# Deeper score look-ahead in the attention phase: a third score bank, five probability places, and two banks for maxima and shifts

A Trainium2 kernel in raw Bass, reviewed for correctness before it was run.

## The reference

~~~python
import numpy as np
import jax
import jax.numpy as jnp
def _softmax(x, axis=-1):
    return jax.nn.softmax(x, axis=axis)
def _gelu(x):
    return jax.nn.gelu(x, approximate=True)
def _silu(x):
    return jax.nn.silu(x)
def _sigmoid(x):
    return jax.nn.sigmoid(x)
def _layernorm(x, axis=-1, eps=1e-5):
    m = jnp.mean(x, axis=axis, keepdims=True)
    v = jnp.var(x, axis=axis, keepdims=True)
    return (x - m) / jnp.sqrt(v + eps)
def _scatter_add(tgt, idx, src, axis=0):
    return tgt.at[idx].add(src)
def _segment_sum(src, seg, n):
    return jax.ops.segment_sum(src, seg, n)
kernel_name = 'mk_conv_preact_d1_conv_nhwc1024_a5e183'
def setup_inputs(seed: int = 0):
    np.random.seed(seed)
    _w = jnp.asarray
    def _rec_inputs():
        import jax
        import jax.numpy as jnp
        _gk = jax.random.key(seed)
        x = -0.0002928 + 1 * jax.random.normal(jax.random.fold_in(_gk, 1), (2, 16, 128, 1024), jnp.float32)
        return x
    x = _rec_inputs()
    def _L0_conv_setup():
        import jax, jax.numpy as jnp
        import numpy as np
        EMBED_DIM = 1024
        NUM_HEADS = 16
        LB_HEADS = 8
        LA_HEADS = 8
        HEAD_DIM = EMBED_DIM // NUM_HEADS
        def _masked_attention(xf, Wq, Wk, Wv, lookahead):
            q = jnp.einsum('bnd,hed->bhne', xf, Wq)
            k = jnp.einsum('bnd,hed->bhne', xf, Wk)
            v = jnp.einsum('bnd,hed->bhne', xf, Wv)
            scale = 1.0 / jnp.sqrt(jnp.asarray(q.shape[-1], q.dtype))
            s = jnp.einsum('bhqe,bhke->bhqk', q, k) * scale
            n = s.shape[-1]
            i = jnp.arange(n)
            mask = i[:, None] <= i[None, :] if lookahead else i[:, None] >= i[None, :]
            s = jnp.where(mask, s, jnp.finfo(s.dtype).min)
            p = jax.nn.softmax(s, axis=-1)
            return jnp.einsum('bhqk,bhke->bhqe', p, v)
        key = jax.random.key(seed)
        ks = jax.random.split(key, 8)
        B, T, F, D = (2, 16, 128, EMBED_DIM)
        def xavier(k, shape):
            fan_out, fan_in = (shape[-2], shape[-1])
            lim = float(np.sqrt(6.0 / (fan_in + fan_out)))
            return jax.random.uniform(k, shape, jnp.float32, -lim, lim)
        return {'x': jax.random.normal(ks[0], (B, T, F, D), jnp.float32), 'Wq_lb': xavier(ks[1], (LB_HEADS, HEAD_DIM, D)), 'Wk_lb': xavier(ks[2], (LB_HEADS, HEAD_DIM, D)), 'Wv_lb': xavier(ks[3], (LB_HEADS, HEAD_DIM, D)), 'Wq_la': xavier(ks[4], (LA_HEADS, HEAD_DIM, D)), 'Wk_la': xavier(ks[5], (LA_HEADS, HEAD_DIM, D)), 'Wv_la': xavier(ks[6], (LA_HEADS, HEAD_DIM, D)), 'Wo': xavier(ks[7], (D, D))}
    _L0_conv_all = _L0_conv_setup()
    _L0_conv_in = {k: v for k, v in _L0_conv_all.items() if k in ('Wq_lb', 'Wk_lb', 'Wv_lb', 'Wq_la', 'Wk_la', 'Wv_la', 'Wo', )}
    del _L0_conv_all
    return {
        "x": x,
        "L0_conv_Wq_lb": _L0_conv_in["Wq_lb"],
        "L0_conv_Wk_lb": _L0_conv_in["Wk_lb"],
        "L0_conv_Wv_lb": _L0_conv_in["Wv_lb"],
        "L0_conv_Wq_la": _L0_conv_in["Wq_la"],
        "L0_conv_Wk_la": _L0_conv_in["Wk_la"],
        "L0_conv_Wv_la": _L0_conv_in["Wv_la"],
        "L0_conv_Wo": _L0_conv_in["Wo"],
    }
def reference(x, L0_conv_Wq_lb, L0_conv_Wk_lb, L0_conv_Wv_lb, L0_conv_Wq_la, L0_conv_Wk_la, L0_conv_Wv_la, L0_conv_Wo):
    import jax
    import jax.numpy as jnp
    def _L0_conv_ref(x, Wq_lb, Wk_lb, Wv_lb, Wq_la, Wk_la, Wv_la, Wo):
        import jax, jax.numpy as jnp
        import numpy as np
        EMBED_DIM = 1024
        NUM_HEADS = 16
        LB_HEADS = 8
        LA_HEADS = 8
        HEAD_DIM = EMBED_DIM // NUM_HEADS
        def _masked_attention(xf, Wq, Wk, Wv, lookahead):
            q = jnp.einsum('bnd,hed->bhne', xf, Wq)
            k = jnp.einsum('bnd,hed->bhne', xf, Wk)
            v = jnp.einsum('bnd,hed->bhne', xf, Wv)
            scale = 1.0 / jnp.sqrt(jnp.asarray(q.shape[-1], q.dtype))
            s = jnp.einsum('bhqe,bhke->bhqk', q, k) * scale
            n = s.shape[-1]
            i = jnp.arange(n)
            mask = i[:, None] <= i[None, :] if lookahead else i[:, None] >= i[None, :]
            s = jnp.where(mask, s, jnp.finfo(s.dtype).min)
            p = jax.nn.softmax(s, axis=-1)
            return jnp.einsum('bhqk,bhke->bhqe', p, v)
        B, T, F, D = x.shape
        xf = x.reshape(B, T * F, D)
        o_lb = _masked_attention(xf, Wq_lb, Wk_lb, Wv_lb, lookahead=False)
        o_la = _masked_attention(xf, Wq_la, Wk_la, Wv_la, lookahead=True)
        o = jnp.concatenate([o_lb, o_la], axis=1)
        o = o.reshape(B, T * F, D)
        out = jnp.einsum('bnd,od->bno', o, Wo)
        return out.reshape(B, T, F, D)
    def _gn(v, G=32, eps=1e-5):
        B_, H_, W_, C_ = v.shape
        g = v.reshape(B_, H_, W_, G, C_ // G)
        m = jnp.mean(g, axis=(1, 2, 4), keepdims=True)
        s = jnp.var(g, axis=(1, 2, 4), keepdims=True)
        return ((g - m) / jnp.sqrt(s + eps)).reshape(v.shape)
    def _ln_c(v, eps=1e-6):
        m = jnp.mean(v, axis=-1, keepdims=True)
        s = jnp.var(v, axis=-1, keepdims=True)
        return (v - m) / jnp.sqrt(s + eps)
    def _ln_t(v, eps=1e-5):
        m = jnp.mean(v, axis=-1, keepdims=True)
        s = jnp.var(v, axis=-1, keepdims=True)
        return (v - m) / jnp.sqrt(s + eps)
    def _to_tokens(v):
        B_, H_, W_, C_ = v.shape
        return v.reshape(B_, H_ * W_, C_)
    def _from_tokens(t, like):
        return t.reshape(like.shape)
    x = x + _L0_conv_ref(_gn(x), L0_conv_Wq_lb, L0_conv_Wk_lb, L0_conv_Wv_lb, L0_conv_Wq_la, L0_conv_Wk_la, L0_conv_Wv_la, L0_conv_Wo)
    return x
_drawn_inputs = setup_inputs
def setup_inputs(seed=0):
    import zlib
    import numpy as np
    out = dict(_drawn_inputs(seed))
    spreads = {}
    factors = {}
    for name, (base, spread) in spreads.items():
        noise = np.random.default_rng([zlib.crc32(name.encode()), seed]).standard_normal(out[name].shape)
        drawn = base * np.exp(spread * noise) if base else spread * noise
        out[name] = jnp.asarray(drawn.astype(out[name].dtype))
    for name, factor in factors.items():
        out[name] = (out[name] * factor).astype(out[name].dtype)
    return out
~~~

## The kernel before

This version passed the check below.

Parts that the change does not touch are left out, as marked.

~~~python
from contextlib import ExitStack
import concourse.bass as bass
from concourse import mybir
F32 = mybir.dt.float32
F32R = mybir.dt.float32r
BF16 = mybir.dt.bfloat16
ALU = mybir.AluOpType
ACT = mybir.ActivationFunctionType
AX = mybir.AxisListType
P = 128
B = 2
T = 2048
D = 1024
E = 64
HEADS = 8
KINDS = 2
LB, LA = 0, 1
G_HEADS = KINDS * B * HEADS
NC = D // P
NQ = 512
GROUP = 32
GN_EPS = 1e-5
SCALE = float(E) ** -0.5
MASKED = -1.0e30
def reached(eng, sem, value):
    if isinstance(value, int) and value <= 0:
        return
    eng.wait_ge(sem, value)
BLOCKS = 16
PAIR_BLOCKS = 8
V_RAWS = 4
TOK = T // P
V_TILES = PAIR_BLOCKS * (T // NQ)
TILES_KIND = V_TILES + TOK
HALF = T // 2
X_UNITS = 2 * NC
X_SLOTS = 4
X_PLACES = 12
FIRST_ORDER = (0, 1, 4, 5, 2, 3, 6, 7)
def project(nc, xT, wqk, wv, qk_h, qk_l, v_h, v_l):
    with ExitStack() as ctx:
        def sb(name, shape, dt=F32):
            return ctx.enter_context(nc.sbuf_tensor(name, shape, dt))
        def sem(name):
            return ctx.enter_context(nc.semaphore(name))
# ... lines 46 to 64 left out
        with nc.sbuf_tensor("x_first", [P, X_PLACES - X_SLOTS, HALF], F32) as x_first:
# ... lines 66 to 68 left out
        bank = [ctx.enter_context(nc.psum_tensor(f"proj{n}", [P, NQ], F32)) for n in range(8)]
# ... lines 70 to 106 left out
        def raw(b, kind, n):
            return 2 + (b * KINDS + kind) * PAIR_BLOCKS + n
        def unit(b, h):
            return (h // 2, h % 2) if b == 0 else (h % NC, h // NC)
        def columns(half):
            return slice(half * HALF, (half + 1) * HALF)
        def place(b, h):
            return h % X_PLACES if b == 0 else h % X_SLOTS
        def staged(n):
# ... lines 116 to 129 left out
        def _(sp):
# ... lines 131 to 133 left out
            def load_x(b, again, h):
# ... lines 135 to 142 left out
                c, half = unit(b, h)
                sp.dma_start(staged(place(b, h)), xT[b, c][:, columns(half)]).then_inc(x_loaded[place(b, h)], 16)
            def load_v(b, kind):
                for k in range(V_RAWS):
# ... lines 147 to 152 left out
                    sp.dma_start(xs[:, k, :], wv[kind, k]).then_inc(v_loaded[k], 16)
            def store(high, low, t, n):
                slot = t % 2
                for dst, stage, done, stored in ((high, stage_h, out_high, stored_h), (low, stage_l, out_low, stored_l)):
                    sp.wait_ge(done, n + 1)
                    sp.dma_start(dst, stage[:, slot, :].bitcast(F32)).then_inc(stored[slot], 16)
            def load_later(b, kind, n):
# ... lines 160 to 205 left out
            for s in (*stored_h, *stored_l):
                sp.wait_ge(s, 16 * (B * KINDS * TILES_KIND // 2))
        def low_x(eng, b, h, done):
            c, half = unit(b, h)
            eng.wait_ge(x_high, b * X_UNITS + h + 1)
            eng.tensor_tensor(xl[:, c, columns(half)], staged(place(b, h)), xh[:, c, columns(half)].bitcast(F32),
                              ALU.subtract).then_inc(done, 1)
        @block.gpsimd
        def _(pool):
# ... lines 215 to 219 left out
        def _(pe):
# ... lines 221 to 266 left out
            for b in range(B):
                for kind in range(KINDS):
# ... lines 269 to 288 left out
                    for t in range(TOK):
# ... lines 290 to 304 left out
                        last.then_inc(tile_done, 1)
        def split_block(eng, high, u, r, freed):
            reached(eng, tile_done, freed)
            if high:
# ... lines 309 to 311 left out
            else:
                eng.wait_ge(w_high, r + 1)
                eng.tensor_tensor(wl[:, u, :, :], w_raw[:, :].rearrange("p (c e) -> p c e", c=NC),
                                  wh[:, u, :, :].bitcast(F32), ALU.subtract).then_inc(w_low, 1)
        def split_v(eng, high, b, kind):
            reached(eng, tile_done, tile(b, kind, 0))
            for k in range(V_RAWS):
# ... lines 319 to 326 left out
                else:
                    eng.wait_ge(v_high, r * V_RAWS + k + 1)
                    eng.tensor_tensor(vl[:, cs, :], src, vh[:, cs, :].bitcast(F32),
                                      ALU.subtract).then_inc(v_low, 1)
        def high_out(eng, t, n):
            slot = t % 2
            eng.wait_ge(tile_done, n + 1)
            reached(eng, stored_h[slot], n // 2 * 16)
            reached(eng, out_low, n - 1)
            eng.activation(stage_h[:, slot, :], bank[t % 8][:, :], ACT.Copy).then_inc(out_high, 1)
        def low_out(eng, t, n):
            slot = t % 2
            eng.wait_ge(out_high, n + 1)
            reached(eng, stored_l[slot], n // 2 * 16)
            eng.tensor_tensor(stage_l[:, slot, :], bank[t % 8][:, :], stage_h[:, slot, :].bitcast(F32),
                              ALU.subtract).then_inc(out_low, 1)
        def weights_and_tiles(eng, high, b, between):
            part_out = high_out if high else low_out
            for kind in range(KINDS):
# ... lines 346 to 366 left out
        AGAIN = {8: (0, 1), 9: (2, 3), 11: (4, 5), 12: (6, 7)}
        @block.scalar
        def _(act):
            def high_x(b, h):
                c, half = unit(b, h)
                if b == 0 and half == 0:
                    act.wait_ge(x_normal, c + 1)
                elif b == 0:
                    act.wait_ge(x_normal_act, c + 1)
                else:
                    act.wait_ge(x_normal, NC + h + 1)
                    act.wait_ge(tile_done, tile(0, LA, V_TILES + (half + 1) * TOK // 2))
                nc.scalar.activation(xh[:, c, columns(half)], staged(place(b, h)), ACT.Copy).then_inc(x_high, 1)
            def root(k, chunks):
                act.wait_ge(var_ready, k + 1)
                nc.scalar.activation(deviation[:, chunks], group_var[:, chunks],
                                     ACT.Sqrt).then_inc(deviation_ready, 1)
# ... lines 384 to 395 left out
            for c in range(NC):
                root(c, slice(c, c + 1))
                act.wait_ge(offset_ready, c + 1)
                n = place(0, 2 * c + 1)
                nc.scalar.activation(staged(n), staged(n), ACT.Identity, bias=offset[:, c:c + 1],
# ... lines 401 to 406 left out
        def _(dve):
# ... lines 408 to 419 left out
            def centred(k, chunks):
                dve.wait_ge(mean_summed, k + 1)
                nc.vector.tensor_copy(group_mean[:, chunks], bank[7][:, chunks]).then_inc(dve_step, 1)
                dve.wait_ge(dve_step, 4 * k + 1)
                nc.vector.tensor_tensor(centre[:, chunks], channel[:, chunks, 0], group_mean[:, chunks],
                                        ALU.subtract).then_inc(dve_step, 1)
                dve.wait_ge(dve_step, 4 * k + 2)
                nc.vector.tensor_tensor(square[:, chunks], centre[:, chunks], centre[:, chunks],
# ... lines 428 to 435 left out
            def inverted(k, chunks):
                dve.wait_ge(deviation_ready, k + 1)
                nc.vector.reciprocal(inverse[:, chunks], deviation[:, chunks]).then_inc(dve_step, 1)
                dve.wait_ge(dve_step, 4 * k + 4)
            def normal_x(b, h):
# ... lines 441 to 443 left out
                nc.vector.tensor_scalar(staged(n), staged(n), group_mean[:, c:c + 1], inverse[:, c:c + 1],
                                        ALU.subtract, ALU.mult).then_inc(x_normal, 1)
            def between_first(kind, at, t):
                if kind == LB and at == "before":
# ... lines 448 to 465 left out
            def between_second(kind, at, t):
                if at == "first" and t < 2:
                    for h in range(X_UNITS - 8 + 4 * t, X_UNITS - 4 + 4 * t):
                        if t:
                            normal_x(1, h)
                        if h % 2:
                            low_x(dve, 1, h, x_low_dve)
            nc.vector.memset(average[:, :], 0.0).then_inc(average_ready, 1)
            dve.wait_ge(average_ready, 1)
            for k in range(P // GROUP):
                part = slice(k * GROUP, (k + 1) * GROUP)
                nc.vector.memset(average[part, part], 1.0 / GROUP).then_inc(average_ready, 1)
            for h in range(2):
                count_x(0, h)
# ... lines 480 to 482 left out
            for c in range(NC):
                chunk = slice(c, c + 1)
                centred(c, chunk)
                if c + 1 < NC:
                    count_x(0, 2 * c + 2)
                variance(c, chunk)
                if c + 1 < NC:
                    count_x(0, 2 * c + 3)
                inverted(c, chunk)
                nc.vector.tensor_scalar(offset[:, chunk], group_mean[:, chunk], inverse[:, chunk], -1.0,
                                        ALU.mult, ALU.mult).then_inc(offset_ready, 1)
                normal_x(0, 2 * c)
                if c + 1 < NC:
                    gather(c + 1, slice(c + 1, c + 2), 2 * c + 4)
            weights_and_tiles(dve, False, 0, between_first)
            weights_and_tiles(dve, False, 1, between_second)
STAGES = T // NQ
S_TILES = 40
M_UNITS = 40
AHEAD = 3
M_AHEAD = 23
PAIRS = G_HEADS // 2
RR = T // 16
JP = 8
OP_PIECES = 24
DIAGONAL_SLOT = {2: 4, 3: 17, 0: 22, 1: 30}
SHIFT_SLOT = {2: 6, 3: 19, 0: 24, 1: 32}
LEAVE_SLOT = {3: 0, 0: 7, 1: 12, 2: 24}
DIVIDE_SLOT = {3: 1, 0: 9, 1: 14, 2: 26}
ROUND_SLOT = {("high", 0): 4, ("high", 1): 5, ("low", 0): 6, ("low", 1): 7}
OP_SLOT = {n: (9, 23)[n // 12] + n % 12 for n in range(OP_PIECES)}
ADD_SLOT = {0: 21, 1: 35}
LOAD_TILE = (2, 5, 8, 11, 15)
LOW_DVE = (3,)
LOW_POOL = (0, 1, 2)
WO_UNITS = 16
WO_SLOT = {w: 12 + 3 * w // 2 for w in range(WO_UNITS)}
HIGH_DVE = ()
def score_tile(kind, t):
    s = 0
    while t >= 4 * (s + 1):
        t -= 4 * (s + 1)
        s += 1
    over = t - 4 * s
    qb, j = (s, t) if kind == LB else (STAGES - 1 - s, TOK - 1 - t)
# ... lines 528 to 545 left out
def slots(has_next, has_before):
    plan = []
    for t in range(S_TILES):
# ... lines 549 to 559 left out
        for s, at in LEAVE_SLOT.items():
            if at == t and (has_before or s < 3):
                plan.append(("leave", False, s))
        for (part, half), at in ROUND_SLOT.items():
            if at == t and has_before:
                plan.append(("round " + part, False, half))
        for n, at in OP_SLOT.items():
            if at == t and has_before:
# ... lines 568 to 576 left out
def prologue():
    return ([("max", False, n) for n in range(4)] + [("diagonal", False, 0), ("shift", False, 0)]
            + [("max", False, n) for n in range(4, 12)] + [("diagonal", False, 1),
               ("shift", False, 1)]
            + [("max", False, n) for n in range(12, M_AHEAD)]
            + [("scores", False, t) for t in range(AHEAD)])
def attend(nc, x_res, wo, qk_h, qk_l, v_h, v_l, out):
    with ExitStack() as ctx:
        def sb(name, shape, dt=F32):
            return ctx.enter_context(nc.sbuf_tensor(name, shape, dt))
        def sem(name):
            return ctx.enter_context(nc.semaphore(name))
        q1 = sb("q1", [P, 2, T], F32R)
        q2 = sb("q2", [P, 2, T], F32R)
        k1 = sb("k1", [P, 2, T], F32R)
        k2 = sb("k2", [P, 2, T], F32R)
        VC = 3 * E + 1
        v = sb("v", [P, 2, TOK, VC], F32R)
        probs = sb("probs", [P, 4, NQ])
        p_high = sb("p_high", [P, 4, NQ], F32R)
        p_low = sb("p_low", [P, 4, NQ], F32R)
        acc_s = sb("acc_s", [P, NQ])
        inv_c = sb("inv_c", [E, NQ // 32])
        inv = sb("inv", [E, NQ])
        o_full = sb("o_full", [P, JP, RR])
        o_high = sb("o_high", [P, JP, RR], F32R)
        o_low = sb("o_low", [P, JP, RR], F32R)
        wo_h = sb("wo_h", [P, JP, D], F32R)
        wo_l = sb("wo_l", [P, JP, D], F32R)
        res = sb("res", [P, 2, NQ])
        part_max = sb("part_max", [P, 2, 4, 4])
        minus_max = sb("minus_max", [P, 2, 4], F32R)
        eye = sb("eye", [P, P], F32R)
        diagonal = sb("diagonal", [P, 4, P], F32R)
        below = sb("below", [P, P], F32R)
        beyond = sb("beyond", [P, P], F32R)
        def bank(name):
            return ctx.enter_context(nc.psum_tensor(name, [P, NQ], F32))
        scores = [bank(f"scores{n}") for n in range(2)]
        turning = [bank(f"turning{n}") for n in range(3)]
        acc = [bank(f"acc{n}") for n in range(2)]
        rows_bank = bank("rows")
        first_loaded = [sem(f"first_loaded{p}") for p in range(2)]
        second_loaded = [sem(f"second_loaded{p}") for p in range(2)]
        v_loaded = [sem(f"v_loaded{p}") for p in range(2)]
        wo_loaded = [sem(f"wo_loaded{n}") for n in range(2)]
        wo_high = sem("wo_high")
        wo_split = sem("wo_split")
        res_loaded = [sem(f"res_loaded{n}") for n in range(2)]
        cleared = sem("cleared")
        eye_made = sem("eye_made")
        consts = sem("consts")
        max_scored = sem("max_scored")
        max_masked = sem("max_masked")
        max_read = sem("max_read")
        max_ready = sem("max_ready")
        diagonal_made = sem("diagonal_made")
        row_ready = sem("row_ready")
        shift_ready = sem("shift_ready")
        scored = sem("scored")
        score_masked = sem("score_masked")
        exp_done = sem("exp_done")
        high_act = sem("high_act")
        high_dve = sem("high_dve")
        low_pool = sem("low_pool")
        low_dve = sem("low_dve")
        weighed = sem("weighed")
        acc_copied = sem("acc_copied")
        divide_step = sem("divide_step")
# ... lines 646 to 656 left out
        def heads(eng, do):
# ... lines 658 to 667 left out
                        else:
                            do(step, kind, i, p, n)
            pairs(eng, pair)
            for step in ("leave", "invert", "spread", "divide"):
                do(step, LA, PAIRS, 0, 3)
            for part, half in ROUND_SLOT:
                do("round " + part, None, PAIRS, 0, half)
            for half in range(2):
                for n in range(12 * half, 12 * half + 12):
                    do("project", None, PAIRS, 0, n)
                do("add", None, PAIRS, 0, half)
        places = {}
        def take_place(step, kind, i, p, n):
            if step in ("max", "shift"):
                places[step, 2 * i + p, n] = len(places)
        heads(None, take_place)
        taken_by = list(places)
        def turn_bank(step, i, p, n):
            return turning[places[step, 2 * i + p, n] % 3]
        def wait_turn(eng, step, i, p, n):
            place = places[step, 2 * i + p, n]
            if place >= 3:
                before, head, unit = taken_by[place - 3]
                if before == "max":
                    eng.wait_ge(max_read, head * M_UNITS + unit + 1)
                else:
                    eng.wait_ge(shift_ready, head * STAGES + unit + 1)
        def count(i, p, per_head, n):
            return i * (2 * per_head) + (p * per_head + n)
        def taken(members, n):
            return n // 4 * len(members) + sum(m <= n % 4 for m in members)
        HIGH_ACT = tuple(m for m in range(4) if m not in HIGH_DVE)
        def wait_one(eng, sem, members, i, p, n):
            reached(eng, sem, count(i, p, S_TILES // 4 * len(members), taken(members, n)))
        def wait_high(eng, i, p, n):
            if n % 4 in HIGH_DVE:
                wait_one(eng, high_dve, HIGH_DVE, i, p, n)
            else:
                wait_one(eng, high_act, HIGH_ACT, i, p, n)
        def wait_low(eng, i, p, n):
            if n % 4 in LOW_DVE:
                wait_one(eng, low_dve, LOW_DVE, i, p, n)
            else:
                wait_one(eng, low_pool, LOW_POOL, i, p, n)
        def low_part(eng, done, kind, i, p, n):
            part = slice(0, score_tile(kind, n % S_TILES)[5])
            wait_high(eng, i, p, n)
            reached(eng, weighed, count(i, p, S_TILES, n - 3))
            eng.tensor_tensor(p_low[:, n % 4, part], probs[:, n % 4, part],
                              p_high[:, n % 4, part].bitcast(F32), ALU.subtract).then_inc(done, 1)
        def first_head(i, p):
            return isinstance(i, int) and (i, p) == (0, 0)
        def put_diagonal(eng, i, p, n):
            eng.wait_ge(max_ready, count(i, p, STAGES, n + 1))
            reached(eng, row_ready, count(i, p, STAGES, n))
            eng.tensor_tensor(diagonal[:, :, :],
                              eye[:, :].bitcast(F32).rearrange("p (a q) -> p a q", a=1).broadcast_to([P, 4, P]),
                              minus_max[:, n % 2, :].rearrange("p (r a) -> p r a", a=1)
                              .bitcast(F32).broadcast_to([P, 4, P]), ALU.mult).then_inc(diagonal_made, 1)
        block = ctx.enter_context(nc.Block())
        @block.sync
        def _(sp):
            def load_head(i, p, kind, during=None):
                row = i + kind * PAIRS // 2
                def at(tile):
                    if during is not None:
                        sp.wait_ge(weighed, count(*during, S_TILES, tile))
                for dst, loaded, kept, key, tile in (
                        (q1[0:E], first_loaded, qk_h, False, LOAD_TILE[0]), (k1[0:E], first_loaded, qk_h, True, None),
# ... lines 737 to 741 left out
                    sp.dma_start(dst[:, p, :].bitcast(F32), src).then_inc(loaded[p], 16)
                for cols, kept, tile in ((slice(0, E), v_h, LOAD_TILE[3]), (slice(2 * E, 3 * E), v_l, LOAD_TILE[4])):
                    at(tile)
                    sp.dma_start(v[:, p, :, cols].bitcast(F32),
                                 kept[bass.ds(2 * i + p, 1)].rearrange("a p t e -> (a p) t e")).then_inc(v_loaded[p], 16)
            def residual(g, half):
                reached(sp, stored[half], g * 16)
                sp.dma_start(res[:, half, :], x_res[bass.ds(g, 1)].rearrange("a p d -> (a p) d")
                             [:, half * NQ:(half + 1) * NQ]).then_inc(res_loaded[half], 16)
# ... lines 751 to 780 left out
        def _(pool):
            nc.gpsimd.memset(probs[:, 0, 0 * P:1 * P], 0.0).then_inc(eye_made, 1)
            nc.gpsimd.memset(probs[:, 0, 1 * P:2 * P], 0.0).then_inc(eye_made, 1)
            nc.gpsimd.memset(probs[:, 0, 2 * P:3 * P], 0.0).then_inc(eye_made, 1)
            pool.wait_ge(eye_made, 3)
            nc.gpsimd.affine_select(out=probs[:, 0, 0 * P:1 * P], in_=probs[:, 0, 0 * P:1 * P], compare_op=ALU.not_equal, fill=1.0,
                                    base=0, pattern=[[-1, P]], channel_multiplier=1).then_inc(eye_made, 1)
            nc.gpsimd.affine_select(out=probs[:, 0, 1 * P:2 * P], in_=probs[:, 0, 1 * P:2 * P], compare_op=ALU.is_ge, fill=MASKED,
                                    base=0, pattern=[[1, P]], channel_multiplier=-1).then_inc(consts, 1)
            nc.gpsimd.affine_select(out=probs[:, 0, 2 * P:3 * P], in_=probs[:, 0, 2 * P:3 * P], compare_op=ALU.is_ge, fill=MASKED,
                                    base=0, pattern=[[-1, P]], channel_multiplier=1).then_inc(consts, 1)
            pool.wait_ge(consts, 2)
# ... lines 793 to 802 left out
            def do(step, kind, i, p, n):
                if step == "scores" and n % 4 in LOW_POOL:
                    low_part(pool, low_pool, kind, i, p, n)
            heads(pool, do)
        @block.scalar
        def _(act):
            def do(step, kind, i, p, n):
                if step == "shift":
                    act.wait_ge(row_ready, count(i, p, STAGES, n + 1))
                    qb = n if kind == LB else STAGES - 1 - n
                    nc.scalar.activation(q2[E:E + 1, p, qb * NQ:(qb + 1) * NQ],
                                         turn_bank("shift", i, p, n)[E:E + 1, :],
                                         ACT.Copy).then_inc(shift_ready, 1)
                elif step == "scores":
                    s, at, _, _, _, cols, square = score_tile(kind, n)
                    if square is None:
                        act.wait_ge(scored, count(i, p, S_TILES, n + 1))
                    else:
                        act.wait_ge(score_masked, count(i, p, 4 * STAGES, at + 1))
                    wait_low(act, i, p, n - 4)
                    nc.scalar.activation(probs[:, n % 4, 0:cols], scores[n % 2][:, 0:cols], ACT.Exp,
                                         scale=SCALE).then_inc(exp_done, 1)
                    if n % 4 in HIGH_ACT:
                        reached(act, weighed, count(i, p, S_TILES, n - 3))
                        nc.scalar.activation(p_high[:, n % 4, 0:cols], scores[n % 2][:, 0:cols], ACT.Exp,
                                             scale=SCALE).then_inc(high_act, 1)
                elif step == "leave":
                    tiles = -1 if n == 3 else 2 * (n + 1) * (n + 2) - 1
                    act.wait_ge(weighed, count(i, p, S_TILES, tiles + 1))
                    reached(act, o_ready, count(i, p, STAGES, -1 if n == 3 else n))
                    nc.scalar.activation(acc_s[:, :].rearrange("p (a j r) -> p a j r", a=2, j=JP),
                                         acc[n % 2][:, :].rearrange("p (r j a) -> p a j r", j=JP, a=2),
                                         ACT.Copy).then_inc(acc_copied, 1)
                elif step == "weights":
                    act.wait_ge(wo_loaded[n % 2], 16 * (n // 2 + 1))
                    nc.scalar.activation(wo_h[:, n // 2, (n % 2) * NQ:(n % 2 + 1) * NQ], res[:, n % 2, :],
                                         ACT.Copy).then_inc(wo_high, 1)
                elif step == "round high":
                    act.wait_ge(o_ready, count(i, p, STAGES, 0))
                    reached(act, projected, count(i, p, 2, -2))
                    js = slice(n * JP // 2, (n + 1) * JP // 2)
                    nc.scalar.activation(o_high[:, js, :], o_full[:, js, :], ACT.Copy).then_inc(o_high_ready, 1)
            heads(act, do)
        @block.vector
        def _(dve):
            dve.wait_ge(eye_made, 4)
            dve.wait_ge(consts, 2)
            for n, made in enumerate((eye, below, beyond)):
                nc.vector.tensor_copy(made[:, :], probs[:, 0, n * P:(n + 1) * P]).then_inc(consts, 1)
            dve.wait_ge(consts, 5)
            def divided(i, p, n):
                return count(i, p, 3 * STAGES, 3 * n) if n < 3 else count(i, p, 3 * STAGES, -3)
            def div_kind(kind, i, p, n):
                if n == 3 and p == 0 and isinstance(i, int) and i == PAIRS // 2:
                    return LB
                return kind
            def both_parts(kind, i, p, n):
                if n % 4 in HIGH_DVE:
                    cols = score_tile(kind, n % S_TILES)[5]
                    dve.wait_ge(exp_done, count(i, p, S_TILES, n + 1))
                    reached(dve, weighed, count(i, p, S_TILES, n - 3))
                    nc.vector.tensor_copy(p_high[:, n % 4, 0:cols],
                                          probs[:, n % 4, 0:cols]).then_inc(high_dve, 1)
                if n % 4 in LOW_DVE:
                    low_part(dve, low_dve, kind, i, p, n)
            def do(step, kind, i, p, n):
                if step == "diagonal":
                    put_diagonal(dve, i, p, n)
                elif step == "max":
                    s, r, m, _, key, cols, square = max_unit(kind, n)
                    bank_of = turn_bank("max", i, p, n)
                    dve.wait_ge(max_scored, count(i, p, M_UNITS, n + 1))
                    if square is not None:
                        own = bank_of[:, square - key:square - key + P]
                        nc.vector.tensor_tensor(own, own, (beyond if kind == LB else below)[:, :].bitcast(F32),
                                                ALU.add).then_inc(max_masked, 1)
                        dve.wait_ge(max_masked, count(i, p, 4 * STAGES, 4 * s + r + 1))
                    at = r if kind == LB else 3 - r
                    nc.vector.tensor_reduce(part_max[:, s % 2, at, m:m + 1], bank_of[:, 0:cols],
                                            AX.X, ALU.max).then_inc(max_read, 1)
                    if r == 3 and m == s:
                        dve.wait_ge(max_read, count(i, p, M_UNITS, n + 1))
                        nc.vector.tensor_reduce(minus_max[:, s % 2, :], part_max[:, s % 2, :, 0:s + 1],
                                                AX.X, ALU.max, negate=True).then_inc(max_ready, 1)
                elif step == "scores":
                    s, at, _, _, col, _, square = score_tile(kind, n)
                    if square is not None:
                        dve.wait_ge(scored, count(i, p, S_TILES, n + 1))
                        own = scores[n % 2][:, square - col:square - col + P]
                        nc.vector.tensor_tensor(own, own, (below if kind == LB else beyond)[:, :].bitcast(F32),
                                                ALU.add).then_inc(score_masked, 1)
                    if n or p or not isinstance(i, int) or i:
                        both_parts(kind, i, p, n - 1)
                elif step == "values" and n == S_TILES - 1 - AHEAD:
                    if isinstance(i, int) and (i, p) == (PAIRS - 1, 1):
                        both_parts(kind, i, p, S_TILES - 1)
                elif step == "weights":
                    part = (slice(None), n // 2, slice((n % 2) * NQ, (n % 2 + 1) * NQ))
                    dve.wait_ge(wo_high, n + 1)
                    nc.vector.tensor_tensor(wo_l[part], res[:, n % 2, :], wo_h[part].bitcast(F32),
                                            ALU.subtract).then_inc(wo_split, 1)
                elif step == "invert":
                    done = count(i, p, STAGES, n + 1) if n < 3 else count(i, p, STAGES, 0)
                    steps = divided(i, p, n)
                    dve.wait_ge(acc_copied, done)
                    nc.vector.transpose(inv[:, :], acc_s[E:P, :]).then_inc(divide_step, 1)
                    dve.wait_ge(divide_step, steps + 1)
                    nc.vector.reciprocal(inv_c[:, :], inv[:, :].rearrange("e (b c) -> e b c", c=32)[:, :, 0]
# ... lines 911 to 927 left out
                elif step == "round low":
                    dve.wait_ge(o_high_ready, count(i, p, 2, n - 1))
                    js = slice(n * JP // 2, (n + 1) * JP // 2)
                    nc.vector.tensor_tensor(o_low[:, js, :], o_full[:, js, :], o_high[:, js, :].bitcast(F32),
                                            ALU.subtract).then_inc(o_low_ready, 1)
                elif step == "add":
                    half = n
                    dve.wait_ge(projected, count(i, p, 2, half - 1))
                    dve.wait_ge(res_loaded[half], 16 * count(i, p, 1, 0))
                    nc.vector.tensor_tensor(res[:, half, :], rows_bank[:, :], res[:, half, :],
                                            ALU.add).then_inc(added, 1)
            heads(dve, do)
        @block.tensor
        def _(pe):
            pe.wait_ge(consts, 5)
            def do(step, kind, i, p, n):
                if step == "max":
                    _, _, _, qc, key, cols, _ = max_unit(kind, n)
                    if n == 0:
                        pe.wait_ge(first_loaded[p], 64 * (i + 1))
                    wait_turn(pe, "max", i, p, n)
                    to = turn_bank("max", i, p, n)
                    nc.tensor.matmul(to[:, 0:cols], q1[:, p, qc * P:(qc + 1) * P],
                                     k1[:, p, key:key + cols], start=True, stop=True).then_inc(max_scored, 1)
                elif step == "shift":
                    if first_head(i, p) and n == 0:
                        pe.wait_ge(cleared, 10)
                    pe.wait_ge(diagonal_made, count(i, p, STAGES, n + 1))
                    wait_turn(pe, "shift", i, p, n)
                    nc.tensor.matmul(turn_bank("shift", i, p, n)[:, :], v[:, 0, 0, E:E + 1].broadcast_to([P, P]), diagonal[:, :, :],
                                     start=True, stop=True).then_inc(row_ready, 1)
                elif step == "scores":
                    s, at, qb, j, col, cols, _ = score_tile(kind, n)
                    if n == 0:
                        pe.wait_ge(second_loaded[p], 32 * (i + 1))
                    if at == 0:
                        pe.wait_ge(shift_ready, count(i, p, STAGES, s + 1))
                    if (n - 2) % 4 in HIGH_ACT:
                        wait_one(pe, high_act, HIGH_ACT, i, p, n - 2)
                    else:
                        reached(pe, exp_done, count(i, p, S_TILES, n - 1))
                    keys = slice(j * P, (j + 1) * P)
                    queries = slice(qb * NQ + col, qb * NQ + col + cols)
                    to = scores[n % 2]
                    nc.tensor.matmul(to[:, 0:cols], k1[:, p, keys], q1[:, p, queries], start=True, stop=False)
                    nc.tensor.matmul(to[:, 0:cols], k2[:, p, keys], q2[:, p, queries],
                                     start=False, stop=True).then_inc(scored, 1)
                elif step == "values":
                    s, at, _, j, col, cols, _ = score_tile(kind, n)
                    first, final = at == 0, at == 4 * (s + 1) - 1
                    if n == 0:
                        pe.wait_ge(v_loaded[p], 32 * (i + 1))
                    if first:
                        reached(pe, acc_copied, count(i, p, STAGES, s - 1))
                    wait_low(pe, i, p, n)
                    high, low = p_high[:, n % 4, 0:cols], p_low[:, n % 4, 0:cols]
                    sums = acc[s % 2]
                    nc.tensor.matmul(sums[:, col:col + cols], v[:, p, j, 0:P], high, start=first, stop=False,
                                     skip_group_check=True)
                    nc.tensor.matmul(sums[0:E + 1, col:col + cols], v[:, p, j, P:VC], high, start=False,
                                     stop=False, skip_group_check=True)
                    nc.tensor.matmul(sums[:, col:col + cols], v[:, p, j, 0:P], low, start=False, stop=final,
                                     skip_group_check=True).then_inc(weighed, 1)
                elif step == "project":
                    half, piece = n // 12, n % 12
                    if n == 0:
                        pe.wait_ge(o_low_ready, count(i, p, 2, 0))
                    if piece == 0:
                        reached(pe, added, count(i, p, 2, half - 2))
                    cols = slice(half * NQ, (half + 1) * NQ)
                    products = [(j, o, w) for j in range(JP)
                                for o, w in ((o_high, wo_h), (o_high, wo_l), (o_low, wo_h))]
                    for k in range(piece * 2, piece * 2 + 2):
                        j, o, w = products[k]
                        last = nc.tensor.matmul(rows_bank[:, :], o[:, j, :], w[:, j, cols],
                                                start=(k == 0), stop=(k == 23))
                    if piece == 11:
# ... lines 1005 to 1009 left out
def kernel(**inputs):
# ... lines 1011 to 1030 left out
    ins = {k: nc.dram_tensor(k, a.shape, F32, kind="ExternalInput").ap() for k, a in arrays.items()}
    qk_h, qk_l = (nc.dram_tensor(name, (G_HEADS, P, T), F32, kind="Internal").ap() for name in ("qk_h", "qk_l"))
    v_h, v_l = (nc.dram_tensor(name, (G_HEADS, P, TOK, E), F32, kind="Internal").ap() for name in ("v_h", "v_l"))
    out = nc.dram_tensor("out", (G_HEADS, P, D), F32, kind="ExternalOutput").ap()
# ... lines 1035 to 1039 left out
~~~

## The change

The change lets the tensor engine run four score tiles ahead of the value products instead of three. To pay for this, one PSUM bank moves from the `turning` ring (3 to 2) to the `scores` ring (2 to 3), and `probs`, `p_high` and `p_low` grow from four places to five. Score banks are now picked by a running tile number through `score_bank`, because 40 tiles per head do not divide by 3. The shift of stage 2 moves to slot 8 to suit the new look-ahead.

~~~diff
--- before.py
+++ after.py
@@ -498,16 +498,19 @@
             weights_and_tiles(dve, False, 1, between_second)
 STAGES = T // NQ
 S_TILES = 40
 M_UNITS = 40
-AHEAD = 3
+AHEAD = 4
+P_PLACES = 5
+SCORE_BANKS = 3
+TURN_BANKS = 2
 M_AHEAD = 23
 PAIRS = G_HEADS // 2
 RR = T // 16
 JP = 8
 OP_PIECES = 24
 DIAGONAL_SLOT = {2: 4, 3: 17, 0: 22, 1: 30}
-SHIFT_SLOT = {2: 6, 3: 19, 0: 24, 1: 32}
+SHIFT_SLOT = {2: 8, 3: 19, 0: 24, 1: 32}
 LEAVE_SLOT = {3: 0, 0: 7, 1: 12, 2: 24}
 DIVIDE_SLOT = {3: 1, 0: 9, 1: 14, 2: 26}
 ROUND_SLOT = {("high", 0): 4, ("high", 1): 5, ("low", 0): 6, ("low", 1): 7}
 OP_SLOT = {n: (9, 23)[n // 12] + n % 12 for n in range(OP_PIECES)}
@@ -591,11 +594,11 @@
         k1 = sb("k1", [P, 2, T], F32R)
         k2 = sb("k2", [P, 2, T], F32R)
         VC = 3 * E + 1
         v = sb("v", [P, 2, TOK, VC], F32R)
-        probs = sb("probs", [P, 4, NQ])
-        p_high = sb("p_high", [P, 4, NQ], F32R)
-        p_low = sb("p_low", [P, 4, NQ], F32R)
+        probs = sb("probs", [P, P_PLACES, NQ])
+        p_high = sb("p_high", [P, P_PLACES, NQ], F32R)
+        p_low = sb("p_low", [P, P_PLACES, NQ], F32R)
         acc_s = sb("acc_s", [P, NQ])
         inv_c = sb("inv_c", [E, NQ // 32])
         inv = sb("inv", [E, NQ])
         o_full = sb("o_full", [P, JP, RR])
@@ -611,10 +614,10 @@
         below = sb("below", [P, P], F32R)
         beyond = sb("beyond", [P, P], F32R)
         def bank(name):
             return ctx.enter_context(nc.psum_tensor(name, [P, NQ], F32))
-        scores = [bank(f"scores{n}") for n in range(2)]
-        turning = [bank(f"turning{n}") for n in range(3)]
+        scores = [bank(f"scores{n}") for n in range(SCORE_BANKS)]
+        turning = [bank(f"turning{n}") for n in range(TURN_BANKS)]
         acc = [bank(f"acc{n}") for n in range(2)]
         rows_bank = bank("rows")
         first_loaded = [sem(f"first_loaded{p}") for p in range(2)]
         second_loaded = [sem(f"second_loaded{p}") for p in range(2)]
@@ -682,19 +685,21 @@
                 places[step, 2 * i + p, n] = len(places)
         heads(None, take_place)
         taken_by = list(places)
         def turn_bank(step, i, p, n):
-            return turning[places[step, 2 * i + p, n] % 3]
+            return turning[places[step, 2 * i + p, n] % TURN_BANKS]
         def wait_turn(eng, step, i, p, n):
             place = places[step, 2 * i + p, n]
-            if place >= 3:
-                before, head, unit = taken_by[place - 3]
+            if place >= TURN_BANKS:
+                before, head, unit = taken_by[place - TURN_BANKS]
                 if before == "max":
                     eng.wait_ge(max_read, head * M_UNITS + unit + 1)
                 else:
                     eng.wait_ge(shift_ready, head * STAGES + unit + 1)
         def count(i, p, per_head, n):
             return i * (2 * per_head) + (p * per_head + n)
+        def score_bank(i, p, n):
+            return scores[count(i, p, S_TILES, n) % SCORE_BANKS]
         def taken(members, n):
             return n // 4 * len(members) + sum(m <= n % 4 for m in members)
         HIGH_ACT = tuple(m for m in range(4) if m not in HIGH_DVE)
         def wait_one(eng, sem, members, i, p, n):
@@ -711,11 +716,11 @@
                 wait_one(eng, low_pool, LOW_POOL, i, p, n)
         def low_part(eng, done, kind, i, p, n):
             part = slice(0, score_tile(kind, n % S_TILES)[5])
             wait_high(eng, i, p, n)
-            reached(eng, weighed, count(i, p, S_TILES, n - 3))
-            eng.tensor_tensor(p_low[:, n % 4, part], probs[:, n % 4, part],
-                              p_high[:, n % 4, part].bitcast(F32), ALU.subtract).then_inc(done, 1)
+            reached(eng, weighed, count(i, p, S_TILES, n - P_PLACES + 1))
+            eng.tensor_tensor(p_low[:, n % P_PLACES, part], probs[:, n % P_PLACES, part],
+                              p_high[:, n % P_PLACES, part].bitcast(F32), ALU.subtract).then_inc(done, 1)
         def first_head(i, p):
             return isinstance(i, int) and (i, p) == (0, 0)
         def put_diagonal(eng, i, p, n):
             eng.wait_ge(max_ready, count(i, p, STAGES, n + 1))
@@ -818,14 +823,14 @@
                     if square is None:
                         act.wait_ge(scored, count(i, p, S_TILES, n + 1))
                     else:
                         act.wait_ge(score_masked, count(i, p, 4 * STAGES, at + 1))
-                    wait_low(act, i, p, n - 4)
-                    nc.scalar.activation(probs[:, n % 4, 0:cols], scores[n % 2][:, 0:cols], ACT.Exp,
+                    wait_low(act, i, p, n - P_PLACES)
+                    nc.scalar.activation(probs[:, n % P_PLACES, 0:cols], score_bank(i, p, n)[:, 0:cols], ACT.Exp,
                                          scale=SCALE).then_inc(exp_done, 1)
                     if n % 4 in HIGH_ACT:
-                        reached(act, weighed, count(i, p, S_TILES, n - 3))
-                        nc.scalar.activation(p_high[:, n % 4, 0:cols], scores[n % 2][:, 0:cols], ACT.Exp,
+                        reached(act, weighed, count(i, p, S_TILES, n - P_PLACES + 1))
+                        nc.scalar.activation(p_high[:, n % P_PLACES, 0:cols], score_bank(i, p, n)[:, 0:cols], ACT.Exp,
                                              scale=SCALE).then_inc(high_act, 1)
                 elif step == "leave":
                     tiles = -1 if n == 3 else 2 * (n + 1) * (n + 2) - 1
                     act.wait_ge(weighed, count(i, p, S_TILES, tiles + 1))
@@ -859,11 +864,11 @@
             def both_parts(kind, i, p, n):
                 if n % 4 in HIGH_DVE:
                     cols = score_tile(kind, n % S_TILES)[5]
                     dve.wait_ge(exp_done, count(i, p, S_TILES, n + 1))
-                    reached(dve, weighed, count(i, p, S_TILES, n - 3))
-                    nc.vector.tensor_copy(p_high[:, n % 4, 0:cols],
-                                          probs[:, n % 4, 0:cols]).then_inc(high_dve, 1)
+                    reached(dve, weighed, count(i, p, S_TILES, n - P_PLACES + 1))
+                    nc.vector.tensor_copy(p_high[:, n % P_PLACES, 0:cols],
+                                          probs[:, n % P_PLACES, 0:cols]).then_inc(high_dve, 1)
                 if n % 4 in LOW_DVE:
                     low_part(dve, low_dve, kind, i, p, n)
             def do(step, kind, i, p, n):
                 if step == "diagonal":
@@ -961,15 +966,12 @@
                     if n == 0:
                         pe.wait_ge(second_loaded[p], 32 * (i + 1))
                     if at == 0:
                         pe.wait_ge(shift_ready, count(i, p, STAGES, s + 1))
-                    if (n - 2) % 4 in HIGH_ACT:
-                        wait_one(pe, high_act, HIGH_ACT, i, p, n - 2)
-                    else:
-                        reached(pe, exp_done, count(i, p, S_TILES, n - 1))
+                    wait_high(pe, i, p, n - SCORE_BANKS)
                     keys = slice(j * P, (j + 1) * P)
                     queries = slice(qb * NQ + col, qb * NQ + col + cols)
-                    to = scores[n % 2]
+                    to = score_bank(i, p, n)
                     nc.tensor.matmul(to[:, 0:cols], k1[:, p, keys], q1[:, p, queries], start=True, stop=False)
                     nc.tensor.matmul(to[:, 0:cols], k2[:, p, keys], q2[:, p, queries],
                                      start=False, stop=True).then_inc(scored, 1)
                 elif step == "values":
@@ -979,9 +981,9 @@
                         pe.wait_ge(v_loaded[p], 32 * (i + 1))
                     if first:
                         reached(pe, acc_copied, count(i, p, STAGES, s - 1))
                     wait_low(pe, i, p, n)
-                    high, low = p_high[:, n % 4, 0:cols], p_low[:, n % 4, 0:cols]
+                    high, low = p_high[:, n % P_PLACES, 0:cols], p_low[:, n % P_PLACES, 0:cols]
                     sums = acc[s % 2]
                     nc.tensor.matmul(sums[:, col:col + cols], v[:, p, j, 0:P], high, start=first, stop=False,
                                      skip_group_check=True)
                     nc.tensor.matmul(sums[0:E + 1, col:col + cols], v[:, p, j, P:VC], high, start=False,
~~~

## The check

The check is the build for the chip, then a run in the instruction-level simulator with its race detector on. The run must end, and the outputs must be finite and agree with the reference within bounds. The ways it can end:

A. it passes
B. a data race: two accesses to the same memory (SBUF, PSUM or DRAM) that nothing orders, a PSUM bank conflict among them
C. a semaphore race: a wait that different increments can meet, or an increment or clear that is not ordered with a wait and can change what the wait sees
D. deadlock or hang: instructions wait on each other for ever, whether the build finds the cycle, the simulator stops, or the run times out
E. NaN or inf turns up in an output or on the way
F. wrong values: finite, but they differ from the reference by more than the check allows
G. a read of memory that was never written or still holds another tile's data, or an access out of bounds
H. the build refuses the kernel: no space, an operand or instruction that the hardware rules do not allow, or a check of the builder such as low-precision accumulation
I. the chip stops the program with an error

## The review, before the run

**Score banks (least trust).** Three engines touch `scores`.

- PE writes `to = score_bank(i, p, n)`, which is bank `count % 3`.
- ScalarE reads `score_bank(i, p, n)[:, 0:cols]` twice, for `probs` and for `p_high`.
- VectorE adds the causal mask in place, and the diff has no hunk for that code. It still reads `own = scores[n % 2][:, square - col:square - col + P]`.

The first head is LB, and in stage 0 all four tiles are diagonal:

| tile | PE and ScalarE bank | VectorE mask bank |
|---|---|---|
| 0 | 0 | 0 |
| 1 | 1 | 1 |
| 2 | 2 | 0 |
| 3 | 0 | 1 |

At tile 2, VectorE waits only on `scored` >= 3, then reads and writes `scores[0]`.

ScalarE's two reads of tile 0 in `scores[0]` wait for `score_masked` >= 1. Nothing makes VectorE wait for them. PE tile 2 calls `wait_high` with n = -1, which comes to zero and is skipped, so `scored` >= 3 carries no ordering from ScalarE's reads of tile 0. `both_parts` for tiles 0, 1 and 2 does nothing, since `LOW_DVE = (3,)` and `HIGH_DVE = ()`.

PE tile 3 also writes `scores[0]`. It waits only for `high_act` >= 1, and nothing orders it against the VectorE add.

Tile 2's mask is therefore unordered with a ScalarE read and with a PE write of the same bank and partitions. The Trainium skill's PSUM page calls two engines on one bank and quadrant at once a collision. Tile 3's mask on `scores[1]` meets tile 1's ScalarE reads and PE tile 4 in the same way.

Values would be wrong too. ScalarE waits for `score_masked` >= 3 and then exponentiates bank 2, which never received its mask. The -1e30 lands in another tile. The race comes first, in the prologue.

**PE reuse of a score bank.** `wait_high(pe, i, p, n - SCORE_BANKS)` waits for the second exponential of the tile that last used the bank. The running count carries this across heads. Safe for PE against ScalarE.

**Probability places.** 40 is a multiple of 5, so `n % P_PLACES` stays continuous across heads. `p_high` and `p_low` wait for `weighed` at n - 4, so tile n - 5 has been consumed. `probs` waits for `wait_low` of n - 5. At n = 0 that is tile 35 of the previous head, which belongs to VectorE: `taken((3,), -5)` = -1, the ninth of ten. Safe. Semaphore membership stays on `n % 4`, independent of the place.

**Turning banks.** `turn_bank` and `wait_turn` both use `TURN_BANKS`, and the wait names the occupant two places back. `max_read` follows the reduction, and `shift_ready` follows the ScalarE copy. Safe.

**Order and deadlock.** Tile 12 opens stage 2 and is now issued at slot 8, the slot of its shift. The emission order within a slot is in left-out lines. If the scores came before the shift, PE would wait on itself there, but the prologue race comes earlier. Stages 3, 0 and 1 have their shift at 19, 24 and 32, ahead of use. The tail call at `S_TILES - 1 - AHEAD` becomes slot 35, where tile 39 is issued, which matches.

**Static indices.** `places` is a dictionary keyed by `2 * i + p`, so `i` must be an integer and indexing the list by `count % 3` builds.

**Space.** PSUM holds 3 + 2 + 2 + 1 = 8 banks. The listed SBUF tensors sum to 210,784 bytes per partition, under the limit of about 208 KiB. Tight, but it fits.

**Uninitialised reads.** The misdirected mask reads columns that tile 0 or tile 1 already wrote in the chosen bank, so NaN fill is not reached first.

**Numerics.** The high/low split and the accumulation flags are unchanged.

Chances: A 2%, B 88%, C 1%, D 2%, E 1%, F 4%, G 1%, H 1%, I 0%.

Forecast: B.

## The result

The version failed with a data race.

~~~text
PsumBankConflict: PSUM bank conflict (core 0): DVE READ(scores0) and the earlier Activation READ(scores0) both use PSUM bank 0, partitions 0-31, and nothing orders them: the earlier instruction is Activation instruction #293 and engine DVE is only synchronized with Activation instructions through #291. Two engines may not access one 2048-byte PSUM bank within the same 32-partition quadrant at the same time, reads included and whether or not their bytes overlap (here partitions 0-127 on Activation and 0-127 on DVE): the bank is one single-ported RAM per partition and the hardware does not arbitrate. On trn2 the NEFF runs to completion and NRT reports TRAINIUM_NC_ERROR_TYPE_PSUM_COLLISION (NRT_EXEC_COMPLETED_WITH_ERR, code 1004), a colliding read can return corrupted data and a colliding Activation or DVE write is mostly dropped; measured for every pairing of a PE write, an Activation read or write and a DVE read or write in one block, clean across quadrants and across banks. Order the two with a semaphore wait, or put them on different banks. (neuron-cc's scheduler fences such pairs, in a pass concourse does not run; Tile serializes the accesses to each PSUM bank.)
Prior Instruction I-10611 : ACT Activation out=[dt.float32r@p_high_set:[[2560, 128], [1, 512]]] in=[dt.float32@scores0_set:[[512, 128], [1, 512]], 0, 0.125, 0] func=ActivationFunctionType.Exp  update:S[high_act]++1
Current Instruction I-17946 : DVE TensorTensor wait:S[scored]>=3 out=[dt.float32@scores0_set:[[512, 128], [1, 128]]] in=[dt.float32@scores0_set:[[512, 128], [1, 128]], dt.float32@below_set:[[128, 128], [1, 128]]] op=AluOpType.add  update:S[score_masked]++1
~~~

## The repair

A later version passed the same check. Against the failing version:

~~~diff
--- before.py
+++ after.py
@@ -503,19 +503,19 @@
 P_PLACES = 5
 SCORE_BANKS = 3
 TURN_BANKS = 2
 M_AHEAD = 23
 PAIRS = G_HEADS // 2
 RR = T // 16
 JP = 8
 OP_PIECES = 24
 DIAGONAL_SLOT = {2: 4, 3: 17, 0: 22, 1: 30}
-SHIFT_SLOT = {2: 8, 3: 19, 0: 24, 1: 32}
+SHIFT_SLOT = {2: 7, 3: 19, 0: 24, 1: 32}
 LEAVE_SLOT = {3: 0, 0: 7, 1: 12, 2: 24}
 DIVIDE_SLOT = {3: 1, 0: 9, 1: 14, 2: 26}
 ROUND_SLOT = {("high", 0): 4, ("high", 1): 5, ("low", 0): 6, ("low", 1): 7}
 OP_SLOT = {n: (9, 23)[n // 12] + n % 12 for n in range(OP_PIECES)}
 ADD_SLOT = {0: 21, 1: 35}
 LOAD_TILE = (2, 5, 8, 11, 15)
 LOW_DVE = (3,)
 LOW_POOL = (0, 1, 2)
 WO_UNITS = 16
@@ -887,19 +887,19 @@
                                             AX.X, ALU.max).then_inc(max_read, 1)
                     if r == 3 and m == s:
                         dve.wait_ge(max_read, count(i, p, M_UNITS, n + 1))
                         nc.vector.tensor_reduce(minus_max[:, s % 2, :], part_max[:, s % 2, :, 0:s + 1],
                                                 AX.X, ALU.max, negate=True).then_inc(max_ready, 1)
                 elif step == "scores":
                     s, at, _, _, col, _, square = score_tile(kind, n)
                     if square is not None:
                         dve.wait_ge(scored, count(i, p, S_TILES, n + 1))
-                        own = scores[n % 2][:, square - col:square - col + P]
+                        own = score_bank(i, p, n)[:, square - col:square - col + P]
                         nc.vector.tensor_tensor(own, own, (below if kind == LB else beyond)[:, :].bitcast(F32),
                                                 ALU.add).then_inc(score_masked, 1)
                     if n or p or not isinstance(i, int) or i:
                         both_parts(kind, i, p, n - 1)
                 elif step == "values" and n == S_TILES - 1 - AHEAD:
                     if isinstance(i, int) and (i, p) == (PAIRS - 1, 1):
                         both_parts(kind, i, p, S_TILES - 1)
                 elif step == "weights":
                     part = (slice(None), n // 2, slice((n % 2) * NQ, (n % 2 + 1) * NQ))
~~~

## Which parts matter

Each of these was run through the same check:

- only the part of the repair at lines 512 to 512 (from `SHIFT_SLOT = {2: 8, 3: 19, 0: 24, 1: 32}`) of the failing version: failed with a data race, as before
- only the part of the repair at lines 896 to 896 (from `own = scores[n % 2][:, square - col:square - col + P]`) of the failing version: deadlocked ("DeadlockException: Deadlock detected! / simulate(): machine quiescent with 15 timeline(s) still parked — deadlock: /   core 0 I-10662: parked on SemWait { wait: SyncWait { sync_type: semaphore, id: 165, ant_name: Some("scored"), wait_mode: sem_ge_imm, wait_value: Some(13), wait_reg: None }, receive_overhead_ns: 4 }")

## Why

**The fault.** The change picks score banks with `scores[count(i, p, S_TILES, n) % SCORE_BANKS]`, where `SCORE_BANKS = 3`. PE and ScalarE use it through `score_bank(i, p, n)`. The VectorE mask was left on the old two-bank rule: `own = scores[n % 2][:, square - col:square - col + P]`. The two rules agree for tiles 0 and 1 of the first head and part at tile 2.

**How the message arises.** `dve.wait_ge(scored, count(i, p, S_TILES, n + 1))` gives 3 for `i = p = 0`, `n = 2`, so the reported `wait:S[scored]>=3` is the mask of tile 2 of the first head. Its operand `below_set` confirms kind LB. It works on `scores[2 % 2]`, which is `scores0`, while PE put tile 2 in bank 2.

The earlier instruction is a ScalarE `Exp` from `scores0` into `p_high` that updates `high_act`. Among tiles 0 to 3, only 0 and 3 use bank 0. Tile 3 needs a fourth `score_masked` increment, which VectorE gives after the third, so the earlier instruction belongs to tile 0.

Nothing orders the pair. The mask itself waits only for `scored` >= 3, and by the message VectorE's earlier waits reach only ScalarE instruction #291, not #293. For tile 2, PE calls `wait_high(pe, i, p, n - SCORE_BANKS)` with -1. `taken` then gives -4 + 4 = 0, and `reached` skips the wait. So three score tiles can finish before any ScalarE read of tile 0.

In the version before, PE waited for `high_act` of `n - 2` before tile 2. `scored` >= 3 therefore implied that tile 0's reads of bank 0 were over, and VectorE used that bank correctly.

**What the repair does.** The line `own = score_bank(i, p, n)[:, square - col:square - col + P]` sends the mask to the bank PE wrote and ScalarE will read. PE wrote that bank after waiting for the exponentials of tile n - 3. It writes the bank again only after those of tile n, and these follow `score_masked`. This is a cure: it restores the order and also the right target. Run alone, it removed the race report.

**The second fault.** Run alone, that line deadlocks with a wait for `scored` at 13, the score product of tile 12 in the first head. `SHIFT_SLOT` decides this; with both parts the check passes. The `SHIFT_SLOT` part alone still fails with the race, so it has nothing to do with the reported fault.

Tile 12 opens stage 2, so PE first does `pe.wait_ge(shift_ready, count(i, p, STAGES, s + 1))`, here 3. The prologue issues tiles 0 to 3, so slot 8 issues tile 12. The change put the stage-2 shift in slot 8 too.

The order inside a slot is in lines left out; the deadlock fits scores before shift. PE then stands at tile 12's scores, with its own stage-2 shift product later in its stream. That product must raise `row_ready` before ScalarE can raise `shift_ready`. ScalarE likewise stands at tile 12's scores, waiting for `scored` >= 13, with its shift copy after it. PE thus waits for an increment that depends on PE's own later instruction. Slot 7 places the shift ahead of tile 12 on both engines.

**Not settled.** The deadlock message does not name the parked engine. Moving the shift may also change its turn in the two `turning` banks, and no run separates that from the slot order. The old slot 6 with the mask line corrected was not run. PE's write of tile 3 into `scores0` is also unordered with the stray mask by the code, but the message names only the ScalarE read.

## On a chip

Yes. The PSUM page of the Trainium skill says an overlapping ScalarE read and VectorE access of one bank and quadrant raises `PSUM_COLLISION` (status 1004) and can give the readers wrong data; a write that collided only with a read landed intact. By the code, even without an overlap, tile 2's mask lands in `scores0` and ScalarE exponentiates tile 2 in `scores2` unmasked, so those probabilities would be wrong. This version also has the stage-2 shift in slot 8, and those waits do not depend on the mask's bank, so it would be expected to hang at tile 12 before it could end with wrong outputs (not run on a chip).

## The review in hindsight

The review was right in letter and place. The deciding step was to list every engine that touches `scores`, including the VectorE mask that no hunk covers, and to tabulate bank against tile: tile 2 gave bank 2 for PE and ScalarE but bank 0 for VectorE. It then closed the order question with a number: "PE tile 2 calls `wait_high` with n = -1, which comes to zero and is skipped". The run reported that pair.

It also worked out that tile 12 shares slot 8 with its shift, and wrote "If the scores came before the shift, PE would wait on itself there". It left this open because the order within a slot is in lines left out, and placed it behind the race. The run with only the mask line repaired deadlocked at `scored` 13, which fits that sentence. No real flaw appears in what the runs can test.

## What to carry to other kernels

When a change alters how a ring of buffers is indexed, search for every use of the ring on every engine, unchanged code included, and tabulate old rule against new for the first few trips. Two rules can agree for a trip or two and then part. When a look-ahead grows, also recompute each fixed schedule slot that feeds it: a producer placed in the same slot as its consumer can deadlock in-order engines. A first failure can hide a second, so carry both checks through to the end.
